# A change to a kernel

A Trainium2 kernel in raw Bass. Each change is traced through the code before it is run; then its result is given, and at the end why.

## The inputs

From the reference program:

~~~python
kernel_name = 'mk_recurrent_d2_jaxref_r8_b454f6'
~~~

The reference program's inputs, by name, type and shape:

~~~text
L0_attn_x: float32 [8, 1024, 128]
L0_attn_time_decay: float32 [128]
L0_attn_time_first: float32 [128]
L0_attn_time_shift: float32 [1, 1, 128]
L0_attn_Wk: float32 [128, 128]
L0_attn_Wv: float32 [128, 128]
L0_attn_Wr: float32 [128, 128]
L0_attn_Wck: float32 [512, 128]
L0_attn_Wcv: float32 [128, 512]
L0_attn_Wcr: float32 [128, 128]
L0_attn_ln1_w: float32 [128]
L0_attn_ln1_b: float32 [128]
L0_attn_ln2_w: float32 [128]
L0_attn_ln2_b: float32 [128]
L0_ffn_cn_w1: float32 [128, 128]
L0_ffn_cn_b1: float32 [128]
L0_ffn_cn_w2: float32 [128, 64]
L0_ffn_cn_b2: float32 [64]
L0_ffn_cn_w3: float32 [64, 32]
L0_ffn_cn_b3: float32 [32]
L0_ffn_cn_w4: float32 [32, 1]
L0_ffn_cn_b4: float32 [1]
L0_ffn_gc_w1: float32 [128, 64]
L0_ffn_gc_b1: float32 [64]
L0_ffn_gc_w2: float32 [64, 32]
L0_ffn_gc_b2: float32 [32]
L0_ffn_gc_w3: float32 [32, 1]
L0_ffn_gc_b3: float32 [1]
L0_ffn_adaptive_range: float32 [1]
L1_attn_wavelengths: float32 [128]
L1_attn_phase_bias: float32 [128]
L1_attn_Wq: float32 [128, 128]
L1_attn_bq: float32 [128]
L1_attn_Wk: float32 [128, 128]
L1_attn_bk: float32 [128]
L1_attn_Wv: float32 [128, 128]
L1_attn_bv: float32 [128]
L1_attn_Wo: float32 [128, 128]
L1_attn_bo: float32 [128]
L1_ffn_wqkv: float32 [2, 128, 1536]
L1_ffn_q_scale: float32 [2, 64]
L1_ffn_k_scale: float32 [2, 64]
L1_ffn_wo: float32 [2, 512, 128]
L1_ffn_ln_g: float32 [2, 128]
L1_ffn_ln_b: float32 [2, 128]
L1_ffn_w1: float32 [2, 128, 682]
L1_ffn_b1: float32 [2, 682]
L1_ffn_w2: float32 [2, 341, 128]
L1_ffn_b2: float32 [2, 128]
~~~

## The kernel

This version passes the check below. Parts that the changes do not touch are left out, as marked.

~~~python
from contextlib import ExitStack
import numpy as np
import concourse.bass as bass
from concourse import mybir
from concourse.alu_op_type import AluOpType as ALU
F32 = mybir.dt.float32
BF16 = mybir.dt.bfloat16
ACT = mybir.ActivationFunctionType
AX = mybir.AxisListType.X
B, T, D = 8, 1024, 128
P = 128
NT = T // P
HALF = 512
LAYERS = 2
HEADS, DH, WIN = 8, 64, 64
INNER = HEADS * DH
PAIRS = HEADS // 2
HID = int(D * 4 * 2 / 3)
CHUNKS = [(0, 128), (128, 128), (256, HID - 256)]
KEYS = P + WIN
EPS = 1e-5
QK_SCALE = 8.0
CYCLES = 3
FF = 4 * D
TWO_PI = 6.283185307179586
# ... lines 26 to 28 left out
ROUND = 12582912.0
PI_IN = float(np.nextafter(np.float32(np.pi), np.float32(0)))
FRONT = {}
# ... lines 32 to 38 left out
FRONT_COLS = _at
VEC = {n: i for i, n in enumerate(
    ["ln1_w", "ln1_b", "ln2_w", "ln2_b", "ts", "u", "cn_b1", "cn_b2", "cn_b3", "cn_b4",
     "gc_b1", "gc_b2", "gc_b3", "ar", "wave", "phase", "bq", "bk", "bv", "bo"])}
CST = {n: i for i, n in enumerate(["eps", "eps_sq", "tiny", "ln_1024", "half_pi"])}
DER = {n: i for i, n in enumerate(
    ["neg_ts", "one_plus_ts", "one_minus_ts", "half_gc_b3", "half_cn_b4", "ar7", "ar3",
     "inv_wave", "theta_q0", "theta_k0", "wave_eps", "half_u"])}
LVEC = {n: i for i, n in enumerate(
    ["qs", "qs_r", "ks", "ks_r", "ln_g", "ln_b", "b1a0", "b1a1", "b1a2", "b1g0", "b1g1", "b1g2", "b2"])}
C_ID, C_TW, C_PAIR, C_HEAD = slice(0, 128), slice(128, 256), slice(256, 384), slice(384, 386)
C_CST = 386
CONST_COLS = C_CST + len(CST)
WQK_COLS = 4 * PAIRS * P
LAYER_COLS = WQK_COLS + INNER + PAIRS * D
MLP_COLS = 2 * HID + len(CHUNKS) * D
class Signal:
    def __init__(self, ctx, nc, name, per, raised=0):
        self.sem = ctx.enter_context(nc.semaphore(name))
        self.per = per
        self.raised = raised
    def at(self, turn, n):
        return turn * self.per + n + self.raised
def build(nc, x_d, front_d, vec_d, layer_d, mlp_d, lvec_d, const_d, table_d, mask_d, out_d):
    ctx = ExitStack()
    with ctx:
        def sb(name, shape, dt=F32):
            return ctx.enter_context(nc.sbuf_tensor(name, shape, dt))
# ... lines 67 to 75 left out
        ident = const[:, C_ID]
# ... lines 77 to 81 left out
        def w(name, rows=P):
            return front[0:rows, FRONT[name]]
        def v(name, rows=P):
            return vec[0:rows, VEC[name]:VEC[name] + 1]
        def dv(name):
            return der[:, DER[name]:DER[name] + 1]
        def cst(name):
            return const[:, C_CST + CST[name]:C_CST + CST[name] + 1]
        def lv(name, rows=P):
            return lvec[0:rows, LVEC[name]:LVEC[name] + 1]
# ... lines 92 to 94 left out
        s_att = sb("s_att", [P, T])
# ... lines 96 to 112 left out
        aa = sb("aa", [P, T + 1])
        h_pad = sb("h_pad", [P, T + 1])
        def as_t(a):
            return a[:, 0:T].rearrange("p (n d) -> p n d", n=NT)
        xn_tt, hn_tt, y_tt = as_t(top), as_t(e_b), as_t(z_c)
        relus = [k_c, v_c, aa, top]
        work = sb("work", [P, 5 * T])
        at = [0]
        def cut(cols):
            at[0] += cols
            return work[:, at[0] - cols:at[0]]
        rot = cut(4 * T).rearrange("p (i k n) -> p i k n", i=2, k=4)
        rn_k = cut(T).rearrange("p (i n) -> p i n", i=2)
        out_tt, gate_c, o_tt = as_t(work[:, 0:T]), work[:, T:2 * T], as_t(work[:, 2 * T:3 * T])
        att_c = work[:, 3 * T:4 * T]
        at[0] = 0
        pt_win = cut(3 * HALF).rearrange("p (i e c k) -> p i e c k", i=3, e=2, c=2)
        mean_c = sb("mean_c", [P, 1])
        g1 = sb("g1", [P, 1])
# ... lines 132 to 138 left out
        ln_t = as_t(big)
        ln_c = big[:, T:2 * T]
        gelus = big[:, 2 * T:2 * T + 3 * HALF].rearrange("p (i n) -> p i n", i=3)
        ff = sb("ff", [P, PAIRS, T])
        v_win = sb("v_win", [P, NT, HEADS, DH])
        squares = ff[:, 0:2, :].rearrange("p i (k n) -> p i k n", k=2)
        v_att = sb("v_att", [P, NT, D + 1])
        p_win = sb("p_win", [P, 3, 2, 2 * P])
        h_s = sb("h_s", [P, T])
        rn_q = sb("rn_q", [P, PAIRS * NT * 2])
        top_s = sb("top_s", [P, 4, 2])
        neg_top = sb("neg_top", [P, 4, 2])
        den = sb("den", [P, 4, 2])
        rden = sb("rden", [P, 4, 2])
        rden_att = sb("rden_att", [P, NT])
        ps = ctx.enter_context(nc.psum_tensor("ps", [P, 8, HALF], F32))
        def both(n):
            return ps[:, n:n + 2, :]
        def flat(a):
            return a[:, :, :].rearrange("p (c n) d -> p c (n d)", c=2)
        def halves(a):
            return a.rearrange("p (c n) -> p c n", c=2)
        def sig(name, per=1, raised=0):
            return Signal(ctx, nc, name, per, raised)
# ... lines 163 to 190 left out
        y_in, x_mid_done = sig("y_in"), sig("x_mid_done")
# ... lines 192 to 196 left out
        pv_ps, pv_r, pv_sb = sig("pv_ps", NT), sig("pv_r", NT), sig("pv_sb", NT)
        at_ps, at_sb, ao_ps, ao_sb = sig("at_ps"), sig("at_sb"), sig("ao_ps"), sig("ao_sb")
        gate1, prod1, prod1_ps, out_done = sig("gate1"), sig("prod1", 2), sig("prod1_ps"), sig("out_done", raised=1)
        UNITS = 2 * len(CHUNKS)
        JOBS = PAIRS * 2
        STEPS = PAIRS * NT
        LAG = 3
        TAIL_SLOTS = 4 + UNITS
        shifted = sig("shifted", 2)
        qk4_ps, vw_ps, vw_sb = sig("qk4_ps", 4 * JOBS), sig("vw_ps", NT), sig("vw_sb", NT)
        sq_sb, norm_ps, norm_ln, norm_ex = sig("sq_sb", 2 * JOBS), sig("norm_ps", JOBS), sig("norm_ln", JOBS), sig("norm_ex", JOBS)
        qn_ln, qn_ex, qn_cl = sig("qn_ln", JOBS), sig("qn_ex"), sig("qn_cl")
        rotated, q_sum, k_sum, k_done = sig("rotated", 4 * JOBS), sig("q_sum", JOBS), sig("k_sum", JOBS), sig("k_done", JOBS)
        s_ps, s_top, s_neg, p_sb = sig("s_ps", STEPS), sig("s_top", STEPS), sig("s_neg", STEPS), sig("p_sb", STEPS)
        pt_ps = sig("pt_ps", STEPS)
# ... lines 212 to 214 left out
        wo_ps, y_mid = sig("wo_ps", raised=1), sig("y_mid")
# ... lines 216 to 219 left out
        down_ps, y_done = sig("down_ps"), sig("y_done", raised=1)
        block = ctx.enter_context(nc.Block())
        @block.sync
        def _(sp):
# ... lines 224 to 226 left out
            sp.dma_start(table[:, :, :], table_d).then_inc(w_in.sem, 16)
            sp.dma_start(work[:, 0:P + 2 * KEYS], mask_d).then_inc(w_in.sem, 16)
            def tokens(a, b):
                return a[b].rearrange("(n p) c -> p n c", p=P)
            def batch(b, more):
                if more:
                    sp.wait_ge(x_mid_done.sem, x_mid_done.at(b, 1))
                    sp.dma_start(x_in[:, :, :], tokens(x_d, b + 1)).then_inc(x_loaded.sem, 16)
                for l in range(LAYERS):
                    li = b * LAYERS + l
                    sp.wait_ge(wo_ps.sem, wo_ps.at(li, 0))
                    sp.dma_start(layer_w[:, :], layer_d[l]).then_inc(lw_loaded.sem, 16)
                    sp.wait_ge(y_done.sem, y_done.at(li, 0))
                    sp.dma_start(mlp_w[:, :], mlp_d[l]).then_inc(mlp_loaded.sem, 16)
                    sp.dma_start(lvec[:, :], lvec_d[l]).then_inc(mlp_loaded.sem, 16)
                sp.wait_ge(out_done.sem, out_done.at(b, 1))
                sp.dma_start(tokens(out_d, b), out_tt).then_inc(out_sent.sem, 16)
# ... lines 244 to 249 left out
        def _(pe):
            mm = nc.tensor.matmul
            def two(bank, lhsT, rhs, rows=P, start=True, stop=True):
                for c in range(2):
                    last = mm(ps[0:rows, bank + c, :], lhsT, rhs[:, c * HALF:(c + 1) * HALF], start=start, stop=stop)
                return last
            def turn8(bank, tiles):
                for i in range(NT):
                    last = nc.tensor.transpose(ps[:, bank + i // 4, (i % 4) * P:(i % 4 + 1) * P], tiles(i), ident)
                return last
# ... lines 260 to 278 left out
                two(6, w("wv"), z_c[:, :]).then_inc(v_ps.sem, 1)
# ... lines 280 to 372 left out
            def finish(bn):
                pe.wait_ge(prod1.sem, prod1.at(bn, 0))
                turn8(4, lambda i: s_att[:, i * P:(i + 1) * P]).then_inc(prod1_ps.sem, 1)
            def similarities(b, after):
                pe.wait_ge(trig.sem, trig.at(b, 4))
                for n in range(2 * NT):
                    c, kt = n // NT, n % NT
                    if n == 2:
                        pe.wait_ge(y_done.sem, y_done.at(b * LAYERS, 0))
                    if n == NT and after:
                        finish(b)
# ... lines 384 to 389 left out
            def middle_part(b, aside):
                pe.wait_ge(va_sb.sem, va_sb.at(b, 1))
                pe.wait_ge(out_done.sem, out_done.at(b, 0))
                for m in range(NT):
                    pe.wait_ge(sim_exp.sem, sim_exp.at(b, NT if m < NT // 2 else 2 * NT))
                    if m >= 2:
                        pe.wait_ge(pv_sb.sem, pv_sb.at(b, m - 1))
                    for kt in range(NT):
                        last = mm(ps[:, 4 + m % 2, 0:D + 1], p_att[:, kt, m * P:(m + 1) * P], v_att[:, kt, :],
                                  start=(kt == 0), stop=(kt == NT - 1))
                    last.then_inc(pv_ps.sem, 1)
                    next(aside, None)
                pe.wait_ge(pv_sb.sem, pv_sb.at(b, NT))
                turn8(0, lambda i: o_tt[:, i, :]).then_inc(at_ps.sem, 1)
                pe.wait_ge(at_sb.sem, at_sb.at(b, 1))
                two(2, w("ao"), att_c).then_inc(ao_ps.sem, 1)
            def layer_part(li, aside):
                wqk = layer_w[:, 0:WQK_COLS].rearrange("p (k h d) -> p k h d", k=4, h=PAIRS)
                wv = layer_w[:, WQK_COLS:WQK_COLS + INNER]
                wo = layer_w[:, WQK_COLS + INNER:].rearrange("p (h d) -> p h d", h=PAIRS)
                w1 = mlp_w[:, 0:2 * HID]
                w2 = mlp_w[:, 2 * HID:].rearrange("p (j d) -> p j d", j=len(CHUNKS))
                pe.wait_ge(lw_loaded.sem, lw_loaded.at(li, 16))
                pe.wait_ge(y_done.sem, y_done.at(li, 0))
                pe.wait_ge(shifted.sem, shifted.at(li, 2))
                for i in range(JOBS + 1):
                    hp, c = i // 2, i % 2
                    if i < JOBS:
                        cols = h_s[:, c * HALF:(c + 1) * HALF]
                        for kind in range(4):
                            if i and kind % 2:
                                pe.wait_ge(rotated.sem, rotated.at(li, 4 * (i - 1) + kind + 1))
                            elif i:
                                pe.wait_ge(sq_sb.sem, sq_sb.at(li, 2 * (i - 1) + kind // 2 + 1))
                            mm(ps[:, kind, :], wqk[:, kind, hp, :], cols, start=True, stop=True).then_inc(qk4_ps.sem, 1)
                        if i >= 2:
                            pe.wait_ge(qn_ln.sem, qn_ln.at(li, i - 1))
                        if i == 1:
                            pe.wait_ge(vw_sb.sem, vw_sb.at(li, 1))
                        mm(ps[:, 4, :], h_s[:, i * P:(i + 1) * P], wv, start=True, stop=True).then_inc(vw_ps.sem, 1)
                        next(aside, None)
                    if i:
                        pe.wait_ge(sq_sb.sem, sq_sb.at(li, 2 * i))
                        if i >= 2:
                            pe.wait_ge(norm_ln.sem, norm_ln.at(li, i - 1))
                        mm(ps[:, 5, :], pair_ones, squares[:, (i - 1) % 2, 1, :], start=True, stop=True)
                        pe.wait_ge(vw_sb.sem, vw_sb.at(li, min(i + 1, JOBS)))
                        if i == JOBS:
                            pe.wait_ge(qn_ln.sem, qn_ln.at(li, i - 1))
                        for t in range(4):
                            last = mm(ps[:, 4, 2 * t:2 * t + 2], squares[:, (i - 1) % 2, 0, t * P:(t + 1) * P], head_ones,
                                      start=True, stop=True)
                        last.then_inc(norm_ps.sem, 1)
                        next(aside, None)
                def scores(n):
                    hp, m = n // NT, n % NT
                    bank = 2 * (n % 2)
                    if n >= 2:
                        pe.wait_ge(p_sb.sem, p_sb.at(li, n - 1))
                    for e in range(2):
                        mm(ps[:, bank + e, 0:KEYS], ident16, first_mask if m == 0 else band_mask, start=True, stop=False)
                    for e in range(2):
                        rows = slice(e * DH, (e + 1) * DH)
                        last = mm(ps[:, bank + e, 0:KEYS], q_rot[rows, hp, m * P:(m + 1) * P],
                                  k_rot[rows, hp, m * P:m * P + KEYS], start=False, stop=True)
                    last.then_inc(s_ps.sem, 1)
                def turn_p(n):
                    m = n % NT
                    pe.wait_ge(p_norm.sem, p_norm.at(li, n + 1))
                    if n:
                        pe.wait_ge(pt_sb[(n - 1) % 2].sem, pt_sb[(n - 1) % 2].at(li, (n - 1) // 2 + 1))
                    for e in range(2):
                        for ch in range(2):
                            if m or ch:
                                last = nc.tensor.transpose(ps[:, 4, (2 * e + ch) * P:(2 * e + ch + 1) * P],
                                                           p_win[:, n % 3, e, ch * P:(ch + 1) * P], ident)
                    last.then_inc(pt_ps.sem, 1)
                def values(n):
                    hp, m = n // NT, n % NT
                    pe.wait_ge(pt_sb[n % 2].sem, pt_sb[n % 2].at(li, n // 2 + 1))
                    if n:
                        pe.wait_ge(o_sb.sem, o_sb.at(li, n))
                    for e in range(2):
                        for ch in range(2):
                            if m or ch:
                                last = mm(ps[e * DH:(e + 1) * DH, 5, 0:P], v_win[:, m - 1 + ch, 2 * hp + e, :],
                                          pt_win[:, n % 3, e, ch, :], start=(ch == 0 or m == 0), stop=(ch == 1))
                    last.then_inc(o_ps.sem, 1)
                pe.wait_ge(k_done.sem, k_done.at(li, JOBS))
                pe.wait_ge(q_sum.sem, q_sum.at(li, JOBS))
                pe.wait_ge(qn_ln.sem, qn_ln.at(li, JOBS))
                pe.wait_ge(norm_ln.sem, norm_ln.at(li, JOBS))
                for n in range(STEPS + LAG):
                    if n < STEPS:
                        scores(n)
                    if 2 <= n < STEPS + 2:
                        turn_p(n - 2)
                    if n >= LAG:
                        values(n - LAG)
                    if n % 2 == 0:
                        next(aside, None)
                pe.wait_ge(o_sb.sem, o_sb.at(li, STEPS))
                for c in range(2):
                    for hp in range(PAIRS):
                        last = mm(ps[:, c, :], wo[:, hp, :], ff[:, hp, c * HALF:(c + 1) * HALF],
                                  start=(hp == 0), stop=(hp == PAIRS - 1))
                last.then_inc(wo_ps.sem, 1)
                next(aside, None)
                pe.wait_ge(shifted2.sem, shifted2.at(li, 1))
                turn8(2, lambda i: h_s[:, i * P:(i + 1) * P]).then_inc(lnl_tp.sem, 1)
                next(aside, None)
                pe.wait_ge(lnl_t.sem, lnl_t.at(li, 1))
                turn8(4, lambda i: ln_t[:, i, :]).then_inc(lnl_ps.sem, 1)
                next(aside, None)
                pe.wait_ge(mlp_loaded.sem, mlp_loaded.at(li, 32))
                pe.wait_ge(lnl_c.sem, lnl_c.at(li, 1))
# ... lines 506 to 518 left out
                                  start=(j == 0), stop=(j == len(CHUNKS) - 1))
                last.then_inc(down_ps.sem, 1)
                next(aside, None)
            def batch(b, aside):
                middle_part(b, aside)
                for l in range(LAYERS):
                    layer_part(b * LAYERS + l, aside)
                for _ in aside:
                    pass
            for _ in block0(0):
                pass
            similarities(0, after=False)
            with pe.Fori(0, B - 1) as b:
# ... lines 532 to 536 left out
        def _(act):
            fn = nc.scalar.activation
            act.wait_ge(ready0.sem, 1)
            def rsqrt_of(k, turn, have, log, out):
                act.wait_ge(have.sem, have.at(turn, 1))
                fn(log_a[:, k, :], mv[:, k, :, 1], ACT.Ln, bias=cst("eps")).then_inc(log.sem, 1)
                act.wait_ge(log.sem, log.at(turn, 1))
                fn(rstd[:, k, :], log_a[:, k, :], ACT.Exp, scale=-0.5).then_inc(out.sem, 1)
            def block0(b):
                yield
                act.wait_ge(ln0_mv.sem, ln0_mv.at(b, 1))
                fn(log_a[:, 0, :], mv[:, 0, :, 1], ACT.Ln, bias=cst("eps")).then_inc(ln0_logs.sem, 1)
                fn(log_b[:, :], mv[:, 0, :, 1], ACT.Ln, bias=cst("eps_sq"), scale=1.0 + EPS).then_inc(ln0_logs.sem, 1)
                act.wait_ge(ln0_logs.sem, ln0_logs.at(b, 1))
                fn(rstd[:, 0, :], log_a[:, 0, :], ACT.Exp, scale=-0.5).then_inc(ln0_rstd.sem, 1)
# ... lines 552 to 655 left out
                fn(v_att[:, :, 0:D].rearrange("p (c n) d -> p c n d", c=2),
                   ps[:, 6:8, :].rearrange("p c (n d) -> p c n d", d=D), ACT.Copy).then_inc(va_sb.sem, 1)
                yield
                for n, (r, co) in enumerate([(k_c, e_a), (v_c, e_b)]):
                    act.wait_ge(reduced.sem, reduced.at(b, n + 1))
                    fn(co[:, :], r[:, :], ACT.Abs).then_inc(abs_s.sem, 1)
                    act.wait_ge(abs_s.sem, abs_s.at(b, n + 1))
                    fn(co[:, :], co[:, :], ACT.Sin, bias=cst("half_pi"), scale=-1.0).then_inc(trig.sem, 1)
                    fn(r[:, :], r[:, :], ACT.Sin).then_inc(trig.sem, 1)
                    yield
                    yield
            def finish(bn):
                act.wait_ge(y_done.sem, y_done.at(bn * LAYERS, 0))
                fn(gate_c, y[:, :], ACT.Tanh, scale=0.5).then_inc(gate1.sem, 1)
            def similarities(b, after):
                if after:
                    finish(b)
                for n in range(2 * NT):
                    c, kt = n // NT, n % NT
                    act.wait_ge(sim_ps.sem, sim_ps.at(b, n + 1))
                    fn(p_att[:, kt, c * HALF:(c + 1) * HALF], ps[:, (n + 2) % 4, :], ACT.Exp, scale=D ** -0.5).then_inc(sim_exp.sem, 1)
            def middle_part(b, aside):
                for m in range(NT):
                    next(aside, None)
                act.wait_ge(at_ps.sem, at_ps.at(b, 1))
                fn(halves(att_c), both(0), ACT.Identity, bias=v("bv")).then_inc(at_sb.sem, 1)
                act.wait_ge(ao_ps.sem, ao_ps.at(b, 1))
                fn(halves(s_att[:, :]), both(2), ACT.Identity, bias=v("bo")).then_inc(ao_sb.sem, 1)
            def layer_part(li, b, aside):
                act.wait_ge(y_in.sem, y_in.at(b, 1))
                act.wait_ge(y_done.sem, y_done.at(li, 0))
                fn(h_s[0:64, :], y[0:64, :], ACT.Copy).then_inc(shifted.sem, 1)
                fn(h_s[64:P, 1:T], y[64:P, 0:T - 1], ACT.Copy).then_inc(shifted.sem, 1)
                for i in range(JOBS + 1):
                    if i < JOBS:
                        if i >= 2:
                            act.wait_ge(norm_ps.sem, norm_ps.at(li, i - 1))
                        for kind in range(2):
                            act.wait_ge(rotated.sem, rotated.at(li, 4 * i + 2 * kind + 1))
                            fn(squares[:, i % 2, kind, :], ps[:, 2 * kind, :], ACT.Square).then_inc(sq_sb.sem, 1)
                        act.wait_ge(vw_ps.sem, vw_ps.at(li, i + 1))
                        fn(v_win[:, i, :, :], ps[:, 4, :].rearrange("p (h d) -> p h d", h=HEADS), ACT.Copy).then_inc(vw_sb.sem, 1)
                        next(aside, None)
                    if i:
                        act.wait_ge(norm_ps.sem, norm_ps.at(li, i))
                        if i >= 3:
                            act.wait_ge(k_done.sem, k_done.at(li, i - 2))
                        fn(rn_k[:, (i - 1) % 2, :], ps[:, 5, :], ACT.Ln, bias=cst("tiny"), scale=2.0 ** 20).then_inc(norm_ln.sem, 1)
                        fn(rn_q[:, 8 * (i - 1):8 * i], ps[:, 4, 0:8], ACT.Ln, bias=cst("tiny"), scale=2.0 ** 20).then_inc(qn_ln.sem, 1)
                        act.wait_ge(norm_ln.sem, norm_ln.at(li, i))
                        fn(rn_k[:, (i - 1) % 2, :], rn_k[:, (i - 1) % 2, :], ACT.Exp, bias=cst("ln_1024"), scale=-0.5).then_inc(norm_ex.sem, 1)
                        next(aside, None)
                act.wait_ge(qn_ln.sem, qn_ln.at(li, JOBS))
                fn(rn_q[:, :], rn_q[:, :], ACT.Exp, bias=cst("ln_1024"), scale=-0.5).then_inc(qn_ex.sem, 1)
                def exps(n):
                    hp, m = n // NT, n % NT
                    if n >= 3:
                        act.wait_ge(pt_ps.sem, pt_ps.at(li, n - 2))
                    act.wait_ge(s_neg.sem, s_neg.at(li, n + 1))
                    for e in range(2):
                        col = (hp * NT + m) * 2 + e
                        last = fn(p_win[:, n % 3, e, 2 * P - KEYS:], ps[:, 2 * (n % 2) + e, 0:KEYS], ACT.Exp,
                                  bias=neg_top[:, n % 4, e:e + 1], scale=rn_q[:, col:col + 1],
                                  accum_out=den[:, n % 4, e:e + 1])
                    last.then_inc(p_sb.sem, 1)
                def copy_pt(n):
                    act.wait_ge(pt_ps.sem, pt_ps.at(li, n + 1))
                    if n >= 3:
                        act.wait_ge(o_ps.sem, o_ps.at(li, n - 2))
                    lo = 0 if n % NT else 1
                    fn(pt_win[:, n % 3, :, lo:, :], ps[:, 4, :].rearrange("p (e c k) -> p e c k", e=2, c=2)[:, :, lo:, :],
                       ACT.Copy).then_inc(pt_sb[0].sem, 1)
                for n in range(STEPS + LAG):
                    if n < STEPS:
                        exps(n)
                    if 2 <= n < STEPS + 2 and n % 2 == 0:
                        copy_pt(n - 2)
                    if n % 2 == 0:
                        next(aside, None)
                next(aside, None)
                act.wait_ge(y_mid.sem, y_mid.at(li, 1))
                fn(h_s[0:64, :], y[0:64, :], ACT.Copy)
                fn(h_s[64:P, 1:T], y[64:P, 0:T - 1], ACT.Copy).then_inc(shifted2.sem, 1)
                next(aside, None)
                rsqrt_of(1, li, lnl_mv, lnl_log, lnl_rstd)
                act.wait_ge(mlp_loaded.sem, mlp_loaded.at(li, 32))
                act.wait_ge(lnl_ps.sem, lnl_ps.at(li, 1))
                fn(halves(ln_c), both(4), ACT.Identity, bias=lv("ln_b"), scale=lv("ln_g")).then_inc(lnl_c.sem, 1)
                next(aside, None)
                for u in range(UNITS):
                    n = CHUNKS[u // 2][1]
                    act.wait_ge(up_ps.sem, up_ps.at(li, u + 1))
                    if u >= 3:
                        act.wait_ge(up_sb.sem, up_sb.at(li, u - 2))
                    fn(gelus[0:n, u % 3, :], ps[0:n, 2 * (u % 3) + 1, :], ACT.Gelu, bias=lv(f"b1g{u // 2}", n)).then_inc(gelu_sb.sem, 1)
                    next(aside, None)
                next(aside, None)
            def batch(b, aside):
                middle_part(b, aside)
                for l in range(LAYERS):
                    layer_part(b * LAYERS + l, b, aside)
                for _ in aside:
                    pass
            for _ in block0(0):
                pass
            similarities(0, after=False)
            with act.Fori(0, B - 1) as b:
# ... lines 763 to 767 left out
        def _(dve):
# ... lines 769 to 771 left out
            for n, s in enumerate((out_sent, out_done, wo_ps, y_done)):
                nc.vector.memset(seed[:, n:n + 1], 0.0).then_inc(s.sem, 1)
            nc.vector.memset(v_att[:, :, D:D + 1], 1.0)
            nc.vector.memset(p_win[:, :, :, 0:2 * P - KEYS], 0.0).then_inc(setup.sem, 1)
            dve.wait_ge(w_in.sem, 16 * 5)
            nc.vector.tensor_copy(mask[:, :], work[:, 0:P + 2 * KEYS])
# ... lines 778 to 794 left out
            def moments(k, turn, src, have, done):
                for i in range(NT):
                    last = nc.vector.bn_stats(stats[:, k, i, :], src(i))
                last.then_inc(have.sem, 1)
                dve.wait_ge(have.sem, have.at(turn, 1))
                nc.vector.memset(carrier[:, k:k + 1], 0.0)
                for i in range(NT):
                    last = nc.vector.bn_aggr(mv[:, k, i, :], stats[:, k, i, :])
                last.then_inc(done.sem, 1)
            def normalise(k, dst, src):
                for i in range(NT):
                    last = ts_(dst[:, i, :], src(i), mv[:, k, i, 0:1], rstd[:, k, i:i + 1], ALU.subtract, ALU.mult)
                return last
            def bank_tile(bank):
                return lambda i: ps[:, bank + i // 4, (i % 4) * P:(i % 4 + 1) * P]
# ... lines 810 to 972 left out
            def finish(bn):
                dve.wait_ge(y_done.sem, y_done.at(bn * LAYERS, 0))
                dve.wait_ge(ao_sb.sem, ao_sb.at(bn, 0))
                tt(s_att[:, :], s_att[:, :], y[:, :], ALU.mult).then_inc(prod1.sem, 1)
                dve.wait_ge(prod1.sem, prod1.at(bn - 1, 1))
                dve.wait_ge(gate1.sem, gate1.at(bn, 0))
                stt(s_att[:, :], gate_c, 1.0, s_att[:, :], ALU.add, ALU.mult).then_inc(prod1.sem, 1)
                dve.wait_ge(prod1_ps.sem, prod1_ps.at(bn, 0))
                stt(flat(out_tt), both(4), 0.5, flat(x_mid), ALU.mult, ALU.add).then_inc(out_done.sem, 1)
            def similarities(b, after):
                if after:
                    finish(b)
                    dve.wait_ge(out_done.sem, out_done.at(b, 0))
                dve.wait_ge(y_c.sem, y_c.at(b, 1))
                nc.vector.tensor_copy(y[:, :], xn1[:, :]).then_inc(y_in.sem, 1)
                dve.wait_ge(x_new.sem, x_new.at(b, 1))
                nc.vector.tensor_copy(x_mid[:, :, :], x_in[:, :, :]).then_inc(x_mid_done.sem, 1)
            def middle_part(b, aside):
                for m in range(NT):
                    dve.wait_ge(pv_ps.sem, pv_ps.at(b, m + 1))
                    nc.vector.reciprocal(rden_att[:, m:m + 1], ps[:, 4 + m % 2, D:D + 1]).then_inc(pv_r.sem, 1)
                    dve.wait_ge(pv_r.sem, pv_r.at(b, m + 1))
                    ts_(o_tt[:, m, :], ps[:, 4 + m % 2, 0:D], rden_att[:, m:m + 1], None, ALU.mult).then_inc(pv_sb.sem, 1)
                    next(aside, None)
                dve.wait_ge(out_sent.sem, out_sent.at(b, 0))
            def layer_part(li, aside):
                dve.wait_ge(mlp_loaded.sem, mlp_loaded.at(li, 32))
                dve.wait_ge(qk4_ps.sem, qk4_ps.at(li, 1))
                nc.vector.memset(k_rot[:, :, 0:WIN], 0.0)
                for i in range(JOBS + 2):
                    if i >= 2:
                        hp, c, slot = (i - 2) // 2, i % 2, i % 2
                        dve.wait_ge(k_sum.sem, k_sum.at(li, i - 1))
                        dve.wait_ge(q_sum.sem, q_sum.at(li, i - 1))
                        dve.wait_ge(norm_ex.sem, norm_ex.at(li, i - 1))
                        stt(k_rot[:, hp, WIN + c * HALF:WIN + (c + 1) * HALF], rn_k[:, slot, :], 1e12, rot[:, slot, 2, :],
                            ALU.min, ALU.mult).then_inc(k_done.sem, 1)
                        dve.wait_ge(k_done.sem, k_done.at(li, i - 1))
                    if i < JOBS:
                        hp, c = i // 2, i % 2
                        for kind, scale in enumerate(("qs", "qs_r", "ks", "ks_r")):
                            dve.wait_ge(qk4_ps.sem, qk4_ps.at(li, 4 * i + kind + 1))
                            stt(rot[:, i % 2, kind, :], ps[:, kind, :], lv(scale), table[:, kind, c * HALF:(c + 1) * HALF],
                                ALU.mult, ALU.mult).then_inc(rotated.sem, 1)
                        next(aside, None)
                    if 1 <= i <= JOBS:
# ... lines 1019 to 1022 left out
                def tops(n):
                    hp, m = n // NT, n % NT
                    dve.wait_ge(s_ps.sem, s_ps.at(li, n + 1))
                    nc.vector.tensor_reduce(top_s[:, n % 4, :], ps[:, 2 * (n % 2):2 * (n % 2) + 2, 0:KEYS], axis=AX,
                                            op=ALU.max).then_inc(s_top.sem, 1)
                    dve.wait_ge(s_top.sem, s_top.at(li, n + 1))
                    col = (hp * NT + m) * 2
                    stt(neg_top[:, n % 4, :], top_s[:, n % 4, :], -1.0, rn_q[:, col:col + 2], ALU.mult, ALU.mult).then_inc(s_neg.sem, 1)
                def copy_pt(n):
                    dve.wait_ge(pt_ps.sem, pt_ps.at(li, n + 1))
                    if n >= 3:
                        dve.wait_ge(o_ps.sem, o_ps.at(li, n - 2))
                    nc.vector.tensor_copy(pt_win[:, n % 3, :, :, :],
                                          ps[:, 4, :].rearrange("p (e c k) -> p e c k", e=2, c=2)).then_inc(pt_sb[1].sem, 1)
                def sums_of_weights(n):
                    dve.wait_ge(p_sb.sem, p_sb.at(li, n + 1))
                    if n >= 4:
                        dve.wait_ge(p_norm.sem, p_norm.at(li, n - 3))
                    nc.vector.reciprocal(rden[:, n % 4, :], den[:, n % 4, :]).then_inc(p_den.sem, 1)
                def outputs(n):
                    hp, m = n // NT, n % NT
                    dve.wait_ge(o_ps.sem, o_ps.at(li, n + 1))
                    nc.vector.tensor_copy(ff[:, hp, m * P:(m + 1) * P], ps[:, 5, 0:P]).then_inc(o_sb.sem, 1)
                for n in range(STEPS + LAG):
                    if n < STEPS:
                        tops(n)
                    if 1 <= n <= STEPS:
                        sums_of_weights(n - 1)
                    if 2 <= n < STEPS + 2 and n % 2 == 1:
                        copy_pt(n - 2)
                    if n >= LAG:
                        outputs(n - LAG)
                    if n % 2 == 0:
                        next(aside, None)
                next(aside, None)
                dve.wait_ge(wo_ps.sem, wo_ps.at(li, 1))
                dve.wait_ge(shifted.sem, shifted.at(li, 2))
                tt(halves(y[:, :]), halves(y[:, :]), both(0), ALU.add).then_inc(y_mid.sem, 1)
                dve.wait_ge(lnl_tp.sem, lnl_tp.at(li, 1))
                moments(1, li, bank_tile(2), lnl_stats, lnl_mv)
                next(aside, None)
                dve.wait_ge(lnl_rstd.sem, lnl_rstd.at(li, 1))
                normalise(1, ln_t, bank_tile(2)).then_inc(lnl_t.sem, 1)
                next(aside, None)
                for u in range(UNITS):
                    j, c = u // 2, u % 2
                    n = CHUNKS[j][1]
                    dve.wait_ge(gelu_sb.sem, gelu_sb.at(li, u + 1))
                    stt(ff[0:n, j, c * HALF:(c + 1) * HALF], ps[0:n, 2 * (u % 3), :], lv(f"b1a{j}", n), gelus[0:n, u % 3, :],
                        ALU.add, ALU.mult).then_inc(up_sb.sem, 1)
                    next(aside, None)
                dve.wait_ge(down_ps.sem, down_ps.at(li, 1))
                stt(halves(y[:, :]), both(0), lv("b2"), halves(y[:, :]), ALU.add, ALU.add).then_inc(y_done.sem, 1)
                next(aside, None)
            def batch(b, aside):
                middle_part(b, aside)
                for l in range(LAYERS):
                    layer_part(b * LAYERS + l, aside)
                for _ in aside:
                    pass
# ... lines 1083 to 1091 left out
        def _(pool):
            add = nc.gpsimd.tensor_tensor
            def block0(b):
                for _ in range(71):
                    yield
                for j in range(4):
                    pool.wait_ge(kc_relu.sem, kc_relu.at(b, j + 1))
                    add(relus[j][:, 0:T], relus[j][:, 0:T], relus[j][:, 0:T], ALU.mult).then_inc(kc_sq.sem, 1)
                    yield
                    yield
            def layer_part(li, aside):
                for i in range(JOBS):
                    hp, c = i // 2, i % 2
                    pool.wait_ge(rotated.sem, rotated.at(li, 4 * i + 2))
                    add(q_rot[:, hp, c * HALF:(c + 1) * HALF], rot[:, i % 2, 0, :], rot[:, i % 2, 1, :], ALU.add).then_inc(q_sum.sem, 1)
                    pool.wait_ge(rotated.sem, rotated.at(li, 4 * i + 4))
                    add(rot[:, i % 2, 2, :], rot[:, i % 2, 2, :], rot[:, i % 2, 3, :], ALU.add).then_inc(k_sum.sem, 1)
                    next(aside, None)
                    next(aside, None)
                for n in range(STEPS + LAG):
                    if 1 <= n <= STEPS:
                        p = p_win[:, (n - 1) % 3, :, 2 * P - KEYS:]
                        pool.wait_ge(p_den.sem, p_den.at(li, n))
                        add(p, p, rden[:, (n - 1) % 4, :].rearrange("p (e u) -> p e u", u=1).broadcast_to((P, 2, KEYS)),
                            ALU.mult).then_inc(p_norm.sem, 1)
                    if n % 2 == 0:
                        next(aside, None)
                for _ in range(TAIL_SLOTS):
                    next(aside, None)
            def batch(b, aside):
                for m in range(NT):
                    next(aside, None)
                for l in range(LAYERS):
                    layer_part(b * LAYERS + l, aside)
                for _ in aside:
                    pass
# ... lines 1128 to 1132 left out
def _pad_rows(a, rows=P, cols=None):
    a = np.asarray(a, np.float32)
    if a.ndim == 1:
        return _pad_rows(a[:, None], rows)[:, 0]
    out = np.zeros((rows, cols or a.shape[1]), np.float32)
    out[:a.shape[0], :a.shape[1]] = a
    return out
def _column(a, repeat=False):
    a = np.asarray(a, np.float32).reshape(-1)
    return np.repeat(a, P) if repeat else _pad_rows(a)
def _by_chunk(a):
    a = _pad_rows(a, -(-a.shape[0] // P) * P)
    return a.reshape(-1, P, a.shape[1]).transpose(1, 0, 2).reshape(P, -1)
def _constants():
# ... lines 1147 to 1168 left out
    table = np.stack([np.tile(cos * scale, (4, 1)) * f(QK_SCALE), sign_rows(sin * scale) * f(QK_SCALE),
                      np.tile(cos / scale, (4, 1)), sign_rows(sin / scale)], axis=1).astype(f)
# ... lines 1171 to 1174 left out
def _layout(i):
    f = lambda n: np.asarray(i[n], np.float32)
    A, G, C, W = "L0_attn_", "L0_ffn_", "L1_attn_", "L1_ffn_"
# ... lines 1178 to 1196 left out
        two = lambda a: np.concatenate([a, a])
# ... lines 1198 to 1201 left out
def kernel(**inputs):
# ... lines 1203 to 1210 left out
    args = [nc.dram_tensor(n, a.shape, mybir.dt.from_np(a.dtype), kind="ExternalInput").ap() for n, a in arrays.items()]
    out = nc.dram_tensor("out", (B, T, D), F32, kind="ExternalOutput").ap()
# ... lines 1213 to 1216 left out
~~~

## The check

Each version is built for the chip and then run in the instruction-level simulator with its race detector on. The run must end, and the outputs must be finite and agree with the reference within bounds. A version can fail by a data race, a semaphore race, a deadlock, NaN or inf, wrong values, a read of memory that it has not written, or a refusal by the build. The simulator fills memory that was never written with NaN and refuses most reads of bytes that still belong to an earlier tile.

## Change 1, to the kernel above

~~~diff
--- before.py
+++ after.py
@@ -116,13 +116,12 @@
             return a[:, 0:T].rearrange("p (n d) -> p n d", n=NT)
         xn_tt, hn_tt, y_tt = as_t(top), as_t(e_b), as_t(z_c)
         relus = [k_c, v_c, aa, top]
-        work = sb("work", [P, 5 * T])
+        work = sb("work", [P, 4 * T])
         at = [0]
         def cut(cols):
             at[0] += cols
             return work[:, at[0] - cols:at[0]]
         rot = cut(4 * T).rearrange("p (i k n) -> p i k n", i=2, k=4)
-        rn_k = cut(T).rearrange("p (i n) -> p i n", i=2)
         out_tt, gate_c, o_tt = as_t(work[:, 0:T]), work[:, T:2 * T], as_t(work[:, 2 * T:3 * T])
         att_c = work[:, 3 * T:4 * T]
         at[0] = 0
@@ -142,8 +141,9 @@
         ff = sb("ff", [P, PAIRS, T])
         v_win = sb("v_win", [P, NT, HEADS, DH])
         squares = ff[:, 0:2, :].rearrange("p i (k n) -> p i k n", k=2)
+        rn_k = ff[:, 2, :].rearrange("p (i n) -> p i n", i=2)
         v_att = sb("v_att", [P, NT, D + 1])
-        p_win = sb("p_win", [P, 3, 2, 2 * P])
+        p_win = sb("p_win", [P, 4, 2, 2 * P])
         h_s = sb("h_s", [P, T])
         rn_q = sb("rn_q", [P, PAIRS * NT * 2])
         top_s = sb("top_s", [P, 4, 2])
@@ -200,9 +200,11 @@
         UNITS = 2 * len(CHUNKS)
         JOBS = PAIRS * 2
         STEPS = PAIRS * NT
-        LAG = 3
+        TURN = 3
+        LAG = TURN + 1
+        STEP_SLOTS = (0, 2, 4, 6, 7)
         TAIL_SLOTS = 4 + UNITS
-        shifted = sig("shifted", 2)
+        shifted, copied, copied2 = sig("shifted"), sig("copied"), sig("copied2")
         qk4_ps, vw_ps, vw_sb = sig("qk4_ps", 4 * JOBS), sig("vw_ps", NT), sig("vw_sb", NT)
         sq_sb, norm_ps, norm_ln, norm_ex = sig("sq_sb", 2 * JOBS), sig("norm_ps", JOBS), sig("norm_ln", JOBS), sig("norm_ex", JOBS)
         qn_ln, qn_ex, qn_cl = sig("qn_ln", JOBS), sig("qn_ex"), sig("qn_cl")
@@ -402,8 +404,8 @@
                 pe.wait_ge(pv_sb.sem, pv_sb.at(b, NT))
                 turn8(0, lambda i: o_tt[:, i, :]).then_inc(at_ps.sem, 1)
                 pe.wait_ge(at_sb.sem, at_sb.at(b, 1))
-                two(2, w("ao"), att_c).then_inc(ao_ps.sem, 1)
-            def layer_part(li, aside):
+                two(4, w("ao"), att_c).then_inc(ao_ps.sem, 1)
+            def layer_part(li, b, l, aside):
                 wqk = layer_w[:, 0:WQK_COLS].rearrange("p (k h d) -> p k h d", k=4, h=PAIRS)
                 wv = layer_w[:, WQK_COLS:WQK_COLS + INNER]
                 wo = layer_w[:, WQK_COLS + INNER:].rearrange("p (h d) -> p h d", h=PAIRS)
@@ -411,22 +413,26 @@
                 w2 = mlp_w[:, 2 * HID:].rearrange("p (j d) -> p j d", j=len(CHUNKS))
                 pe.wait_ge(lw_loaded.sem, lw_loaded.at(li, 16))
                 pe.wait_ge(y_done.sem, y_done.at(li, 0))
-                pe.wait_ge(shifted.sem, shifted.at(li, 2))
+                pe.wait_ge(shifted.sem, shifted.at(li, 1))
+                pe.wait_ge(copied.sem, copied.at(li, 1))
                 for i in range(JOBS + 1):
                     hp, c = i // 2, i % 2
                     if i < JOBS:
                         cols = h_s[:, c * HALF:(c + 1) * HALF]
                         for kind in range(4):
+                            if kind == 3:
+                                if i >= 2:
+                                    pe.wait_ge(qn_ln.sem, qn_ln.at(li, i - 1))
+                                if i == 1:
+                                    pe.wait_ge(vw_sb.sem, vw_sb.at(li, 1))
+                                if i == 0 and l == 0:
+                                    pe.wait_ge(ao_sb.sem, ao_sb.at(b, 1))
+                                mm(ps[:, 4, :], h_s[:, i * P:(i + 1) * P], wv, start=True, stop=True).then_inc(vw_ps.sem, 1)
                             if i and kind % 2:
                                 pe.wait_ge(rotated.sem, rotated.at(li, 4 * (i - 1) + kind + 1))
                             elif i:
                                 pe.wait_ge(sq_sb.sem, sq_sb.at(li, 2 * (i - 1) + kind // 2 + 1))
                             mm(ps[:, kind, :], wqk[:, kind, hp, :], cols, start=True, stop=True).then_inc(qk4_ps.sem, 1)
-                        if i >= 2:
-                            pe.wait_ge(qn_ln.sem, qn_ln.at(li, i - 1))
-                        if i == 1:
-                            pe.wait_ge(vw_sb.sem, vw_sb.at(li, 1))
-                        mm(ps[:, 4, :], h_s[:, i * P:(i + 1) * P], wv, start=True, stop=True).then_inc(vw_ps.sem, 1)
                         next(aside, None)
                     if i:
                         pe.wait_ge(sq_sb.sem, sq_sb.at(li, 2 * i))
@@ -444,6 +450,12 @@
                 def scores(n):
                     hp, m = n // NT, n % NT
                     bank = 2 * (n % 2)
+                    if m == 0:
+                        pe.wait_ge(k_done.sem, k_done.at(li, 2 * hp + 2))
+                        pe.wait_ge(q_sum.sem, q_sum.at(li, 2 * hp + 2))
+                    if n == 0:
+                        pe.wait_ge(sq_sb.sem, sq_sb.at(li, 2 * JOBS))
+                        pe.wait_ge(rotated.sem, rotated.at(li, 4 * JOBS))
                     if n >= 2:
                         pe.wait_ge(p_sb.sem, p_sb.at(li, n - 1))
                     for e in range(2):
@@ -455,6 +467,9 @@
                     last.then_inc(s_ps.sem, 1)
                 def turn_p(n):
                     m = n % NT
+                    if n == 0:
+                        pe.wait_ge(qn_ln.sem, qn_ln.at(li, JOBS))
+                        pe.wait_ge(norm_ln.sem, norm_ln.at(li, JOBS))
                     pe.wait_ge(p_norm.sem, p_norm.at(li, n + 1))
                     if n:
                         pe.wait_ge(pt_sb[(n - 1) % 2].sem, pt_sb[(n - 1) % 2].at(li, (n - 1) // 2 + 1))
@@ -462,7 +477,7 @@
                         for ch in range(2):
                             if m or ch:
                                 last = nc.tensor.transpose(ps[:, 4, (2 * e + ch) * P:(2 * e + ch + 1) * P],
-                                                           p_win[:, n % 3, e, ch * P:(ch + 1) * P], ident)
+                                                           p_win[:, n % 4, e, ch * P:(ch + 1) * P], ident)
                     last.then_inc(pt_ps.sem, 1)
                 def values(n):
                     hp, m = n // NT, n % NT
@@ -475,18 +490,14 @@
                                 last = mm(ps[e * DH:(e + 1) * DH, 5, 0:P], v_win[:, m - 1 + ch, 2 * hp + e, :],
                                           pt_win[:, n % 3, e, ch, :], start=(ch == 0 or m == 0), stop=(ch == 1))
                     last.then_inc(o_ps.sem, 1)
-                pe.wait_ge(k_done.sem, k_done.at(li, JOBS))
-                pe.wait_ge(q_sum.sem, q_sum.at(li, JOBS))
-                pe.wait_ge(qn_ln.sem, qn_ln.at(li, JOBS))
-                pe.wait_ge(norm_ln.sem, norm_ln.at(li, JOBS))
                 for n in range(STEPS + LAG):
                     if n < STEPS:
                         scores(n)
-                    if 2 <= n < STEPS + 2:
-                        turn_p(n - 2)
+                    if TURN <= n < STEPS + TURN:
+                        turn_p(n - TURN)
                     if n >= LAG:
                         values(n - LAG)
-                    if n % 2 == 0:
+                    if n % 8 in STEP_SLOTS:
                         next(aside, None)
                 pe.wait_ge(o_sb.sem, o_sb.at(li, STEPS))
                 for c in range(2):
@@ -496,6 +507,7 @@
                 last.then_inc(wo_ps.sem, 1)
                 next(aside, None)
                 pe.wait_ge(shifted2.sem, shifted2.at(li, 1))
+                pe.wait_ge(copied2.sem, copied2.at(li, 1))
                 turn8(2, lambda i: h_s[:, i * P:(i + 1) * P]).then_inc(lnl_tp.sem, 1)
                 next(aside, None)
                 pe.wait_ge(lnl_t.sem, lnl_t.at(li, 1))
@@ -522,7 +534,7 @@
             def batch(b, aside):
                 middle_part(b, aside)
                 for l in range(LAYERS):
-                    layer_part(b * LAYERS + l, aside)
+                    layer_part(b * LAYERS + l, b, l, aside)
                 for _ in aside:
                     pass
             for _ in block0(0):
@@ -674,18 +686,19 @@
                     c, kt = n // NT, n % NT
                     act.wait_ge(sim_ps.sem, sim_ps.at(b, n + 1))
                     fn(p_att[:, kt, c * HALF:(c + 1) * HALF], ps[:, (n + 2) % 4, :], ACT.Exp, scale=D ** -0.5).then_inc(sim_exp.sem, 1)
+            def shift(li, b):
+                act.wait_ge(y_in.sem, y_in.at(b, 1))
+                act.wait_ge(y_done.sem, y_done.at(li, 0))
+                fn(h_s[64:P, 1:T], y[64:P, 0:T - 1], ACT.Copy).then_inc(shifted.sem, 1)
             def middle_part(b, aside):
+                shift(b * LAYERS, b)
                 for m in range(NT):
                     next(aside, None)
                 act.wait_ge(at_ps.sem, at_ps.at(b, 1))
                 fn(halves(att_c), both(0), ACT.Identity, bias=v("bv")).then_inc(at_sb.sem, 1)
                 act.wait_ge(ao_ps.sem, ao_ps.at(b, 1))
-                fn(halves(s_att[:, :]), both(2), ACT.Identity, bias=v("bo")).then_inc(ao_sb.sem, 1)
-            def layer_part(li, b, aside):
-                act.wait_ge(y_in.sem, y_in.at(b, 1))
-                act.wait_ge(y_done.sem, y_done.at(li, 0))
-                fn(h_s[0:64, :], y[0:64, :], ACT.Copy).then_inc(shifted.sem, 1)
-                fn(h_s[64:P, 1:T], y[64:P, 0:T - 1], ACT.Copy).then_inc(shifted.sem, 1)
+                fn(halves(s_att[:, :]), both(4), ACT.Identity, bias=v("bo")).then_inc(ao_sb.sem, 1)
+            def layer_part(li, aside):
                 for i in range(JOBS + 1):
                     if i < JOBS:
                         if i >= 2:
@@ -709,12 +722,12 @@
                 fn(rn_q[:, :], rn_q[:, :], ACT.Exp, bias=cst("ln_1024"), scale=-0.5).then_inc(qn_ex.sem, 1)
                 def exps(n):
                     hp, m = n // NT, n % NT
-                    if n >= 3:
-                        act.wait_ge(pt_ps.sem, pt_ps.at(li, n - 2))
+                    if n >= 4:
+                        act.wait_ge(pt_ps.sem, pt_ps.at(li, n - 3))
                     act.wait_ge(s_neg.sem, s_neg.at(li, n + 1))
                     for e in range(2):
                         col = (hp * NT + m) * 2 + e
-                        last = fn(p_win[:, n % 3, e, 2 * P - KEYS:], ps[:, 2 * (n % 2) + e, 0:KEYS], ACT.Exp,
+                        last = fn(p_win[:, n % 4, e, 2 * P - KEYS:], ps[:, 2 * (n % 2) + e, 0:KEYS], ACT.Exp,
                                   bias=neg_top[:, n % 4, e:e + 1], scale=rn_q[:, col:col + 1],
                                   accum_out=den[:, n % 4, e:e + 1])
                     last.then_inc(p_sb.sem, 1)
@@ -728,13 +741,12 @@
                 for n in range(STEPS + LAG):
                     if n < STEPS:
                         exps(n)
-                    if 2 <= n < STEPS + 2 and n % 2 == 0:
-                        copy_pt(n - 2)
-                    if n % 2 == 0:
+                    if TURN <= n < STEPS + TURN and (n - TURN) % 2 == 0:
+                        copy_pt(n - TURN)
+                    if n % 8 in STEP_SLOTS:
                         next(aside, None)
                 next(aside, None)
                 act.wait_ge(y_mid.sem, y_mid.at(li, 1))
-                fn(h_s[0:64, :], y[0:64, :], ACT.Copy)
                 fn(h_s[64:P, 1:T], y[64:P, 0:T - 1], ACT.Copy).then_inc(shifted2.sem, 1)
                 next(aside, None)
                 rsqrt_of(1, li, lnl_mv, lnl_log, lnl_rstd)
@@ -753,7 +765,9 @@
             def batch(b, aside):
                 middle_part(b, aside)
                 for l in range(LAYERS):
-                    layer_part(b * LAYERS + l, b, aside)
+                    if l:
+                        shift(b * LAYERS + l, b)
+                    layer_part(b * LAYERS + l, aside)
                 for _ in aside:
                     pass
             for _ in block0(0):
@@ -985,6 +999,7 @@
                     dve.wait_ge(out_done.sem, out_done.at(b, 0))
                 dve.wait_ge(y_c.sem, y_c.at(b, 1))
                 nc.vector.tensor_copy(y[:, :], xn1[:, :]).then_inc(y_in.sem, 1)
+                dve.wait_ge(y_in.sem, y_in.at(b, 1))
                 dve.wait_ge(x_new.sem, x_new.at(b, 1))
                 nc.vector.tensor_copy(x_mid[:, :, :], x_in[:, :, :]).then_inc(x_mid_done.sem, 1)
             def middle_part(b, aside):
@@ -996,6 +1011,7 @@
                     next(aside, None)
                 dve.wait_ge(out_sent.sem, out_sent.at(b, 0))
             def layer_part(li, aside):
+                nc.vector.tensor_copy(h_s[0:64, :], y[0:64, :]).then_inc(copied.sem, 1)
                 dve.wait_ge(mlp_loaded.sem, mlp_loaded.at(li, 32))
                 dve.wait_ge(qk4_ps.sem, qk4_ps.at(li, 1))
                 nc.vector.memset(k_rot[:, :, 0:WIN], 0.0)
@@ -1048,16 +1064,17 @@
                         tops(n)
                     if 1 <= n <= STEPS:
                         sums_of_weights(n - 1)
-                    if 2 <= n < STEPS + 2 and n % 2 == 1:
-                        copy_pt(n - 2)
+                    if TURN <= n < STEPS + TURN and (n - TURN) % 2 == 1:
+                        copy_pt(n - TURN)
                     if n >= LAG:
                         outputs(n - LAG)
-                    if n % 2 == 0:
+                    if n % 8 in STEP_SLOTS:
                         next(aside, None)
                 next(aside, None)
                 dve.wait_ge(wo_ps.sem, wo_ps.at(li, 1))
-                dve.wait_ge(shifted.sem, shifted.at(li, 2))
                 tt(halves(y[:, :]), halves(y[:, :]), both(0), ALU.add).then_inc(y_mid.sem, 1)
+                dve.wait_ge(y_mid.sem, y_mid.at(li, 1))
+                nc.vector.tensor_copy(h_s[0:64, :], y[0:64, :]).then_inc(copied2.sem, 1)
                 dve.wait_ge(lnl_tp.sem, lnl_tp.at(li, 1))
                 moments(1, li, bank_tile(2), lnl_stats, lnl_mv)
                 next(aside, None)
@@ -1073,6 +1090,7 @@
                     next(aside, None)
                 dve.wait_ge(down_ps.sem, down_ps.at(li, 1))
                 stt(halves(y[:, :]), both(0), lv("b2"), halves(y[:, :]), ALU.add, ALU.add).then_inc(y_done.sem, 1)
+                dve.wait_ge(y_done.sem, y_done.at(li, 1))
                 next(aside, None)
             def batch(b, aside):
                 middle_part(b, aside)
@@ -1110,11 +1128,11 @@
                     next(aside, None)
                 for n in range(STEPS + LAG):
                     if 1 <= n <= STEPS:
-                        p = p_win[:, (n - 1) % 3, :, 2 * P - KEYS:]
+                        p = p_win[:, (n - 1) % 4, :, 2 * P - KEYS:]
                         pool.wait_ge(p_den.sem, p_den.at(li, n))
                         add(p, p, rden[:, (n - 1) % 4, :].rearrange("p (e u) -> p e u", u=1).broadcast_to((P, 2, KEYS)),
                             ALU.mult).then_inc(p_norm.sem, 1)
-                    if n % 2 == 0:
+                    if n % 8 in STEP_SLOTS:
                         next(aside, None)
                 for _ in range(TAIL_SLOTS):
                     next(aside, None)
~~~

### Trace

1. Hunks in diff order:
 - `work` shrinks from 5T to 4T columns, and `rn_k` moves to `ff[:, 2, :]`.
 - `p_win` goes from 3 to 4 slots.
 - `TURN = 3`, `LAG = 4` and `STEP_SLOTS` appear. `shifted` becomes one per layer, and `copied`, `copied2` are new.
 - PE: `ao` goes to banks 4-5. The bank-4 `wv` matmul moves ahead of kind 3, with an `ao_sb` wait. The entry waits of the step loop move into `scores` and `turn_p`.
 - ACT: `shift` keeps only rows 64-127 and runs earlier for l = 0.
 - DVE: copies rows 0-63, with waits on `y_in`, `y_mid` and `y_done`; a `shifted` wait is dropped.
 - Pool: `p_win` modulus 4 and new slots.

2. Space. `work` loses 4096 B per partition and `p_win` gains 2*256*4 = 2048 B, so the total falls. Printed users of `work`: `rot` 0..4T, `out_tt` 0..T, `gate_c` T..2T, `o_tt` 2T..3T, `att_c` 3T..4T, `pt_win` 0..1.5T, mask load 512 columns. All fit in 4T. `big` is defined in lines left out; its printed use ends at 3.5T.

3. Does `rn_k` in `ff[:, 2, :]` meet another tenant? ACT writes the first slot at i = 1 after `norm_ps.at(li, 1)`. On PE that follows the previous layer's `down` matmuls, the last readers of `ff`; the Trainium skill states that matmuls complete in program order. DVE's earlier `ff` writes were consumed by them. At the far end, `outputs(16)` is the first write into `ff[:, 2]`. DVE issues it after i = 9, whose `norm_ex` wait (8) covers ACT's last write and whose `k_done` wait (8) covers its own last read. Squares use planes 0-1 only. Disjoint in time.

4. Rows 0-63 of `h_s`. DVE's `tensor_copy(h_s[0:64, :], y[0:64, :])` reads `y`.
 - For l = 0 the last writer is the `y_in` copy, and the new `dve.wait_ge(y_in.sem, ...)` covers its completion.
 - For l = 1 it is the `y_done` stt, covered by `y_done.at(li, 1)` = li+2 at layer end.
 - For the middle copy, `y_mid.at(li, 1)` is waited.

 Old readers of `h_s`: the turn8 of the previous layer precedes `down_ps`, which DVE awaited; the QKV matmuls precede `wo_ps`, also awaited. PE waits `copied` and `copied2` before reading. Same-engine read-after-write is therefore guarded, as the skill says DVE needs.

5. Rows 64-127. ACT's `shift` waits `y_in.at(b, 1)` and `y_done.at(li, 0)` = li+1, so the previous layer's PE reads are over. With the DVE `shifted` wait removed, can the `y += wo` write overtake ACT's read of `y`? PE waits `shifted.at(li, 1)` before any QKV, then issues `wo_ps`, and DVE waits on that. The chain orders it. The later `y_done` write follows `down_ps`, which follows PE's `shifted2` and `copied2` waits.

6. Does the early `shift` stall in a cycle? It waits for DVE's `y_in` in `similarities(b)`. That needs `finish`, which needs `prod1_ps` from PE at n = 8 and ACT's `gate1`. ACT issues `gate1` and every `sim_exp` before `shift`. No cycle in the printed lines.

7. Banks 4-5 for `ao`. PE waits `pv_sb.at(b, 8)` first, so DVE's reads there are finished. ACT reads `both(4)` and raises `ao_sb`. PE's next bank-4 write is the i = 0 `wv` matmul, which waits `ao_sb` for l = 0; bank 5 follows later. For l = 1, `y_done` covers the last gelu and up reads. QK banks 0-1 are freed by `at_sb`, banks 2-3 by `sim_exp` 16. No collision found.

8. Reordered `wv`.
 - i = 0: kinds 0, 1, 2, `wv`, 3; nothing awaits kind 3 ahead of `wv`.
 - i = 1: `wv` waits `vw_sb` 1; ACT needs `rotated` 3 and `vw_ps` 1, both available.
 - i = 4: it waits `qn_ln` 3, from ACT after `norm_ps` 3 and `k_done` 1; DVE gives `k_done` 1 at its i = 2, and PE gave `norm_ps` 3 in trip 3.
 - i = 7: `qn_ln` 6, from the same pattern.

 No wait points forward.

9. Step entry. `scores(0)` waits `k_done` 2, `q_sum` 2, `sq_sb` 16, `rotated` 32: both halves of head pair 0 are written, and banks 0-3 are read out by ACT and DVE. At n = 8 the counts are 4, at n = 24 they are 8. Other pairs' writes to `k_rot` lie in other planes. Bank 4 is first touched by `turn_p(0)` after `qn_ln` 8 and `norm_ln` 8; bank 5 comes after that. The relocated waits cover everything the removed block did.

10. `p_win` with 4 slots. `exps(4)` overwrites slot 0 after `pt_ps.at(li, 1)`, i.e. `turn_p(0)`, which had waited for Pool's `p_norm` 1. At n = 31 it waits for 28, i.e. `turn_p(27)`, slot 3 on both sides. The padding memset spans every slot by `:`. `den[n % 4]`: `exps(n)` waits `s_neg` n+1, which DVE issues after reading `den` for n-4. `neg_top[n % 4]`: `tops(n)` follows `scores(n)`, which waited `exps(n-2)`. `rden` waits `p_norm.at(li, n - 3)`. Four deep suffices.

11. `pt_win` over `rot`. The first copy follows `p_norm` 1, hence `p_den` 1, which DVE issues after its last `rot` read and after `k_sum` 8 and `q_sum` 8. Reuse: `copy_pt(3)` waits `values(0)`. Parity: n-3 even goes to ACT and `pt_sb[0]`, odd to DVE and `pt_sb[1]`, matching PE's index. Even n with m = 0 skips the unwritten half.

12. Pipeline liveness at n = 10. PE `scores(10)` needs `exps(8)`, which needs `turn_p(4)` of trip 7. `turn_p(7)` needs `p_norm` 8 (DVE trip 8) and `copy_pt(6)` (trip 9). `values(6)` needs `copy_pt(6)` and `outputs(5)` (trip 9). DVE `outputs(6)` needs PE trip 10; PE trip 10 needs DVE trip 9 at most. The last trip, 35, does `values(31)` and `outputs(31)`; `copy_pt(31)` is in trip 34. Acyclic.

13. Aside slots. 36 trips give 4*5+2 = 22 on each of PE, ACT, DVE and Pool; the counts stay equal, and each slot closes the same trip. The moved slots shift block0 relative to the layer; block0's body is partly left out, so its own buffers are undecided here.

14. Weighing: no fault met. The riskiest new access is `rn_k` in `ff[:, 2, :]`, closed by `norm_ps` at the front and by DVE's `norm_ex` and `k_done` waits at the back. The remaining doubt is the unseen `big` and block0 lines. The forecast is a pass.

Verdict before the run: it passes the check (chance of passing: 85 in 100).

### Result

The version passed the check.

## Why change 1 passed

A near version failed with a data race:

~~~text
PsumBankConflict: PSUM bank conflict (core 0): Activation READ(ps) and the earlier PE WRITE(ps) both use PSUM bank 2, partitions 0-31, and nothing orders them: the earlier instruction is PE instruction #234 and engine Activation is only synchronized with PE instructions through #231.
Prior Instruction I-469 :  PE Matmult out=[dt.float32@ps_set+1024:[[4096, 128], [1, 512]]] in=[dt.float32@h_s_set:[[1024, 128], [1, 512]], dt.float32@layer_w_set+1024:[[3072, 128], [1, 128]]] start_tensor_calc=True stop_tensor_calc=True tile_size=(128, 128) tile_position=(0, 0)  update:S[qk4_ps]++1
[cut]
~~~

From that version to this one:

~~~diff
--- before.py
+++ after.py
@@ -405,6 +405,6 @@
                 turn8(0, lambda i: o_tt[:, i, :]).then_inc(at_ps.sem, 1)
                 pe.wait_ge(at_sb.sem, at_sb.at(b, 1))
-                two(2, w("ao"), att_c).then_inc(ao_ps.sem, 1)
-            def layer_part(li, aside):
+                two(4, w("ao"), att_c).then_inc(ao_ps.sem, 1)
+            def layer_part(li, b, l, aside):
                 wqk = layer_w[:, 0:WQK_COLS].rearrange("p (k h d) -> p k h d", k=4, h=PAIRS)
                 wv = layer_w[:, WQK_COLS:WQK_COLS + INNER]
@@ -426,4 +426,6 @@
                                 if i == 1:
                                     pe.wait_ge(vw_sb.sem, vw_sb.at(li, 1))
+                                if i == 0 and l == 0:
+                                    pe.wait_ge(ao_sb.sem, ao_sb.at(b, 1))
                                 mm(ps[:, 4, :], h_s[:, i * P:(i + 1) * P], wv, start=True, stop=True).then_inc(vw_ps.sem, 1)
                             if i and kind % 2:
@@ -533,5 +535,5 @@
                 middle_part(b, aside)
                 for l in range(LAYERS):
-                    layer_part(b * LAYERS + l, aside)
+                    layer_part(b * LAYERS + l, b, l, aside)
                 for _ in aside:
                     pass
@@ -696,5 +698,5 @@
                 fn(halves(att_c), both(0), ACT.Identity, bias=v("bv")).then_inc(at_sb.sem, 1)
                 act.wait_ge(ao_ps.sem, ao_ps.at(b, 1))
-                fn(halves(s_att[:, :]), both(2), ACT.Identity, bias=v("bo")).then_inc(ao_sb.sem, 1)
+                fn(halves(s_att[:, :]), both(4), ACT.Identity, bias=v("bo")).then_inc(ao_sb.sem, 1)
             def layer_part(li, aside):
                 for i in range(JOBS + 1):
~~~

The weakest place is the handover of the `ao` result to the QKV matmuls. In the passing kernel ACT read `both(2)` into `s_att` and only then, in `layer_part`, issued the copies raising `shifted`. PE's wait `shifted.at(li, 2)` therefore also covered that read.

The change issues `shift` at the top of ACT's `middle_part`, before the `ao` read, so `shifted` no longer says anything about it.

The near version still used banks 2-3. Its message names PE #234, writing `ps_set+1024` from `layer_w_set+1024`: 1024/512 is bank 2, and 1024 in `wqk` is kind 2, head pair 0. ACT was synchronized only through #231, three instructions earlier, likely the last `ao` matmul, with kinds 0 and 1 between.

This version puts `ao` in banks 4-5. Before the next bank-4 write, PE executes `pe.wait_ge(ao_sb.sem, ao_sb.at(b, 1))` for `i == 0 and l == 0`. Bank 5 is written only later on the same PE queue. Banks 2-3 were already freed by `sim_exp`, banks 0-1 by `at_sb`.

The rule comes from the message, which names bank 2, partitions 0-31: two engines' accesses to one bank in one 32-partition quadrant need an order. The Trainium skill's PSUM page says a collision raises an error and spoils data; the chip case is not run.

The trace in hindsight. Step 7 decided the case: it moved through banks 4-5, found the `ao_sb` wait before the i = 0 `wv` matmul, and cleared banks 0-3 by `at_sb` and `sim_exp` 16. It did not state why that wait became necessary, namely that step 5's early `shift` removed the order `shifted` used to carry. Step 14 ranked `rn_k` as riskiest instead.

The recounted figures hold, among them 22 slots, 36 trips and `turn_p(27)` for `exps(31)`. Step 6 rested on loop order in left-out lines, step 7 on left-out up matmuls for l = 1, and step 13 left block0's buffers open. The simulator pass settles those doubts for this run only.

To carry over. When an instruction that raises a semaphore is moved earlier on its engine, list the earlier accesses on that engine which the old wait also covered, and see that each PSUM bank involved is ordered before another engine's next access to it.
